# A change to a kernel

A Trainium2 kernel in raw Bass. Each change is traced through the code before it is run; then its result is given, and at the end why.

## The inputs

From the reference program:

~~~python
kernel_name = 'mk_macaron_d1_jaxref_r8_67ffb7'
~~~

The reference program's inputs, by name, type and shape:

~~~text
L0_attn_x: float32 [8, 256, 128]
L0_attn_W_in: float32 [128, 512]
L0_attn_conv_w: float32 [256, 1, 4]
L0_attn_conv_b: float32 [256]
L0_attn_A_log: float32 [16]
L0_attn_D: float32 [256]
L0_attn_W_x: float32 [256, 96]
L0_attn_W_dt: float32 [64, 256]
L0_attn_b_dt: float32 [256]
L0_attn_W_out: float32 [256, 128]
L0_ffn_ln1_g: float32 [128]
L0_ffn_ln1_b: float32 [128]
L0_ffn_attn_w: float32 [128, 128]
L0_ffn_ln2_g: float32 [128]
L0_ffn_ln2_b: float32 [128]
L0_ffn_gate_w: float32 [8, 128]
L0_ffn_gate_proj: float32 [8, 512, 128]
L0_ffn_up_proj: float32 [8, 512, 128]
L0_ffn_down_proj: float32 [8, 128, 512]
~~~

## The kernel

This version passes the check below. Parts that the changes do not touch are left out, as marked.

~~~python
from contextlib import ExitStack
import concourse.bass as bass
from concourse import mybir
ALU = mybir.AluOpType
ACT = mybir.ActivationFunctionType
F32 = mybir.dt.float32
BF16 = mybir.dt.bfloat16
U32 = mybir.dt.uint32
P = 128
D = 128
NT = 16
GT = 4
NG = NT // GT
GW = GT * P
NE = 8
FI = 512
NI = FI // P
DI = 256
NH = DI // P
NB = 8
L = 256
GB = GW // L
NS = 16
# ... lines 24 to 30 stand in the diff
    with ctx:
        def sb(name, shape, dt=F32):
            return ctx.enter_context(nc.sbuf_tensor(name, shape, dt))
        def sem(name):
            return ctx.enter_context(nc.semaphore(name))
        bank = ctx.enter_context(nc.psum_tensor("bank", [P, 8, 512], F32))
        x = sb("x", [P, NT, D])
        normed = sb("normed", [P, NT, D])
        x0 = sb("x0", [P, NT, D])
        hid = sb("hid", [P, NT, D])
        aT = sb("aT", [P, NT * P])
        tT = sb("tT", [P, NT * P])
        gate_w = sb("gate_w", [P, NE, FI])
        up_w = sb("up_w", [P, NE, FI])
        down_w = sb("down_w", [P, NE, NI, D])
        attn_w = sb("attn_w", [P, D])
        router_w = sb("router_w", [P, NE])
        ln_cols = sb("ln_cols", [P, 4])
        ident = sb("ident", [P, P])
        iota8 = sb("iota8", [P, NE])
        eps = sb("eps", [P, 1])
        stats = sb("stats", [P, NT, 6])
        mv = sb("mv", [P, NT, 2])
        std = sb("std", [P, NT])
        rstd = sb("rstd", [P, NT])
        logits = sb("logits", [P, NT, NE])
        top = sb("top", [P, NT, 8])
        topi = sb("topi", [P, NT, 8], U32)
        topf = sb("topf", [P, NT, 2])
# ... lines 60 to 68 stand in the diff
        w_in = sb("w_in", [P, 2 * DI])
        conv_w = sb("conv_w", [P, NH, KC])
        cols = sb("cols", [P, 3, NH])
        w_dtlr = sb("w_dtlr", [P, NH, DR])
        w_bc = sb("w_bc", [P, NH, 3 * 2 * NS])
        w_dt = sb("w_dt", [DR, DI])
        w_out = sb("w_out", [P, NH, D])
        a_col = sb("a_col", [P, NS])
        u_raw = sb("u_raw", [P, NH, NB, L + KC - 1])
        dt = u_raw[:].rearrange("p h b l -> p (h b l)")[:, 0:NH * NB * L].rearrange("p (h b l) -> p h b l", h=NH, b=NB)
# ... lines 79 to 85 stand in the diff
        sel = sb("sel", [96, 2 * NS, P], BF16)
        sp_relu, sp_tmp = sg, act
        sp_exp = aT[:, 0:2 * GW].rearrange("p (s n) -> p s n", s=2)
        sp_ln = aT[:, 2 * GW:4 * GW].rearrange("p (s n) -> p s n", s=2)
        yg = aT[:, 0:NH * GW].rearrange("p (s n) -> p s n", s=NH)
        def scan_buffer(t):
            return t[:].rearrange("p a b -> p (a b)").rearrange("p (s n) -> p s n", s=2)
        decay = scan_buffer(normed)
# ... lines 94 to 99 stand in the diff
        dve_step = sem("dve_step"); act_step = sem("act_step")
        var_ready = sem("var_ready"); std_ready = sem("std_ready"); normed_ready = sem("normed_ready")
# ... lines 102 to 116 stand in the diff
        block = ctx.enter_context(nc.Block())
        LN_RUNS = 2 + 2 + 1 + 2
        FFN_LN = [[0, 1, 2], [4, 5, 6]]
        MAMBA_LN = 3
        TURN = {1: 0, 2: 1, 3: 2, 5: 3, 6: 4}
        @block.sync
        def _(sp):
            sp.dma_start(x[:], a["x"].rearrange("(t p) d -> p t d", p=P)).then_inc(x_in, 16)
            sp.dma_start(ln_cols[:], a["ln_cols"]).then_inc(small_in, 16)
            sp.dma_start(attn_w[:], a["attn_w"]).then_inc(small_in, 16)
            sp.dma_start(router_w[:], a["router_w"]).then_inc(small_in, 16)
            sp.dma_start(gate_w[:], a["gate_w"]).then_inc(big_in, 16)
            sp.dma_start(up_w[:], a["up_w"]).then_inc(big_in, 16)
            sp.dma_start(down_w[:], a["down_w"]).then_inc(big_in, 16)
            sp.dma_start(w_in[:], a["w_in"]).then_inc(mamba_in, 16)
            sp.dma_start(conv_w[:], a["conv_w"]).then_inc(mamba_in, 16)
            sp.dma_start(cols[:], a["cols"]).then_inc(mamba_in, 16)
            sp.dma_start(w_dtlr[:], a["w_dtlr"]).then_inc(mamba_in, 16)
            sp.dma_start(w_bc[:], a["w_bc"]).then_inc(mamba_in, 16)
# ... lines 136 to 145 stand in the diff
            g.memset(ident[:], 0.0).then_inc(pool_step, 1)
            g.memset(sel[:], 0.0).then_inc(pool_step, 1)
# ... lines 148 to 154 stand in the diff
                ins = g.affine_select(out=sel[:], in_=sel[:], compare_op=ALU.not_equal, fill=1.0, base=-32 * part,
# ... lines 156 to 181 stand in the diff
                e, l, r, t = sp_exp[:, s, :], sp_ln[:, s, :], sp_relu[:, s, :], sp_tmp[:, s, :]
                d = dt[:, h, GB * gq:GB * (gq + 1), :].rearrange("p b l -> p (b l)")
                uq = u[:, h, GB * gq:GB * (gq + 1), :].rearrange("p b l -> p (b l)")
                pool.wait_ge(sp_ready, q + 1)
                for ins in (lambda: g.tensor_scalar(t, e, 1.0, 1.0, ALU.add, ALU.subtract),
                            lambda: g.tensor_tensor(t, e, t, ALU.subtract),
                            lambda: g.tensor_tensor(t, t, l, ALU.add),
                            lambda: g.tensor_tensor(d, t, r, ALU.add)):
                    ins().then_inc(pool_step, 1)
# ... lines 191 to 197 stand in the diff
            def std_of(k):
                eng.wait_ge(var_ready, k + 1)
                s.activation(std[:], mv[:, :, 1], ACT.Sqrt, bias=eps[:, 0:1]).then_inc(std_ready, 1)
            def turned_out(k, dst, scale, bias):
                for g in range(NG):
                    n = NG * TURN[k] + g
                    eng.wait_ge(turned, n + 1)
                    s.activation(dst[:, bass.ts(g, GW)], bank[:, n % 2, :], ACT.Identity, bias=bias, scale=scale)\
                        .then_inc(turned_used, 1)
            def ffn(r):
                base = STEPS * r
                std_of(FFN_LN[r][0])
                std_of(FFN_LN[r][1])
                turned_out(FFN_LN[r][1], aT, ln_cols[:, 0:1], ln_cols[:, 1:2])
                std_of(FFN_LN[r][2])
                turned_out(FFN_LN[r][2], tT, ln_cols[:, 2:3], ln_cols[:, 3:4])
                eng.wait_ge(gap_ready, r + 1)
                s.activation(ew[:], gap[:], ACT.Exp).then_inc(ew_ready, 1)
                def silu(n, p):
                    eng.wait_ge(gu_ready, n + 1)
                    eng.wait_ge(mul_done, n + 1)
                    s.activation(sg[:, p, :], bank[:, p, :], ACT.Silu).then_inc(silu_done, 1)
                def evac(n, p):
# ... lines 221 to 240 stand in the diff
            eng.wait_ge(mamba_in, MAMBA_LOADS)
            for g in range(NG):
                eng.wait_ge(uz_ready, g + 1)
                for h in range(NH):
                    s.activation(u_raw[:, h, GB * g:GB * (g + 1), KC - 1:],
                                 bank[:, 4 + h, :].rearrange("p (b l) -> p b l", l=L), ACT.Copy)
                    s.activation(u[:, h, GB * g:GB * (g + 1), :].rearrange("p b l -> p (b l)"), bank[:, 4 + h, :],
                                 ACT.Identity, bias=cols[:, 0, h:h + 1], scale=conv_w[:, h, KC - 1:KC])
                for h in range(NH):
                    ins = s.activation(zs[:, h, bass.ts(g, GW)], bank[:, 6 + h, :], ACT.Silu)
                ins.then_inc(uz_used, 1)
            for h in range(NH):
                eng.wait_ge(conv_done, h + 1)
                uh = u[:, h, :, :].rearrange("p b l -> p (b l)")
                s.activation(uh, uh, ACT.Silu).then_inc(u_ready, 1)
            s.activation(a_col[:], a_col[:], ACT.Exp).then_inc(act_step, 1)
            eng.wait_ge(act_step, 1)
            s.activation(a_col[:], a_col[:], ACT.Copy, scale=-1.0).then_inc(act_step, 1)
            for g in range(NG):
                eng.wait_ge(bcx_ready, g + 1)
                s.activation(dtlr[:, bass.ts(g, GW)], bank[0:DR, g % 2, :], ACT.Copy).then_inc(dtlr_ready, 1)
            for q in range(NG * NH):
                h = q % NH
                p = q % 2
                eng.wait_ge(dtx_ready, q + 1)
                if q >= 2:
                    eng.wait_ge(dt_ready, q - 1)
                x_in_bank = bank[:, 4 + q % 4, :]
                s.activation(sp_exp[:, p, :], x_in_bank, ACT.Abs, bias=cols[:, 2, h:h + 1]).then_inc(act_step, 1)
                s.activation(sp_relu[:, p, :], x_in_bank, ACT.Relu, bias=cols[:, 2, h:h + 1]).then_inc(dtx_used, 1)
                eng.wait_ge(act_step, 2 * q + 3)
                s.activation(sp_exp[:, p, :], sp_exp[:, p, :], ACT.Exp, scale=-1.0).then_inc(act_step, 1)
                eng.wait_ge(act_step, 2 * q + 4)
                s.activation(sp_ln[:, p, :], sp_exp[:, p, :], ACT.Ln, bias=1.0).then_inc(sp_ready, 1)
            eng.wait_ge(zero_ready, 1)
            eng.wait_ge(dt_ready, NG * NH)
            eng.sem_inc(decay_ready, AHEAD)
            decay_v = decay.rearrange("p s (h b l) -> p s h b l", h=NH, b=GB)
            with eng.Fori(0, NG) as c:
                for n in range(NS):
                    m = c * NS + n
                    eng.wait_ge(scan_done, m + 1)
                    eng.sem_inc(decay_begun, 1)
                    for h in range(NH):
                        ins = s.activation(decay_v[:, n % 2, h, :, 1:L], dt[:, h, bass.ts(c, GB), 1:L],
                                           ACT.Exp, scale=a_col[:, n:n + 1])
# ... lines 287 to 289 left out
        def _(pe):
            t = nc.tensor
            def turn_group(k, g):
                n = NG * TURN[k] + g
                pe.wait_ge(normed_ready, n + 1)
                if n >= 2:
                    pe.wait_ge(turned_used, n - 1)
                for i in range(GT):
                    ins = t.transpose(bank[:, n % 2, bass.ts(i, P)], normed[:, GT * g + i, :], ident[:])
                ins.then_inc(turned, 1)
            def ffn(r):
                base = STEPS * r
                k1, k2 = FFN_LN[r][1:]
                for g in range(NG):
                    turn_group(k1, g)
                    n = NG * r + g
                    pe.wait_ge(turned_used, NG * TURN[k1] + g + 1)
                    if n >= 2:
                        pe.wait_ge(attn_used, n - 1)
                    for i in range(GT):
                        ins = t.matmul(bank[:, 2 + g % 2, bass.ts(i, P)], aT[:, bass.ts(GT * g + i, P)], attn_w[:],
                                       start=True, stop=True)
                    ins.then_inc(attn_ready, 1)
                for g in range(NG):
                    turn_group(k2, g)
                    pe.wait_ge(turned_used, NG * TURN[k2] + g + 1)
                    for i in range(GT):
                        j = GT * g + i
# ... lines 318 to 370 stand in the diff
            ffn(0)
            for g in range(NG):
                turn_group(MAMBA_LN, g)
            pe.wait_ge(mamba_in, MAMBA_LOADS)
            for g in range(NG):
                pe.wait_ge(turned_used, NG * TURN[MAMBA_LN] + g + 1)
                if g == 0:
                    pe.wait_ge(x_ready, 1)
                else:
                    pe.wait_ge(uz_used, g)
                for q in range(2 * NH):
                    ins = t.matmul(bank[:, 4 + q, :], w_in[:, bass.ts(q, P)], aT[:, bass.ts(g, GW)], start=True, stop=True)
                ins.then_inc(uz_ready, 1)
            pe.wait_ge(u_ready, NH)
            for g in range(NG):
# ... lines 386 to 388 left out
                for h in range(NH):
                    t.matmul(bank[0:DR, g % 2, :], w_dtlr[:, h, :], u[:, h, GB * g:GB * (g + 1), :].rearrange("p b l -> p (b l)"),
                             start=(h == 0), stop=(h == NH - 1))
                for h in range(NH):
                    ins = t.matmul(bank[0:96, 2 + g % 2, :], w_bc[:, h, :], u[:, h, GB * g:GB * (g + 1), :].rearrange("p b l -> p (b l)"),
                                   start=(h == 0), stop=(h == NH - 1))
                ins.then_inc(bcx_ready, 1)
            pe.wait_ge(uz_used, NG)
            for q in range(NG * NH):
# ... lines 398 to 400 left out
                t.matmul(bank[:, 4 + q % 4, :], w_dt[:, bass.ts(q % NH, P)], dtlr[:, bass.ts(q // NH, GW)],
                         start=True, stop=True).then_inc(dtx_ready, 1)
            pe.wait_ge(bc_split, NG)
            pe.wait_ge(dtx_used, NG * NH)
            pe.sem_inc(bc_ready, AHEAD)
            pe.sem_inc(y_added, AHEAD)
            with pe.Fori(0, NG) as c:
                def spread(n):
                    m = c * NS + n
                    pe.wait_ge(read_done, m + 1)
                    t.matmul(bank[:, n % 2, :], sel[:, n, :], bc_hi[:, bass.ts(c, GW)], start=True, stop=True)
                    t.matmul(bank[:, 2 + n % 2, :], sel[:, NS + n, :], bc_hi[:, bass.ts(c, GW)], start=True, stop=True)\
# ... lines 413 to 415 left out
                for n in range(NS):
                    m = c * NS + n
                    pe.wait_ge(read_done, m + 1 + AHEAD)
                    if n == 0:
                        pe.wait_ge(y_used, c + 1)
                    for h in range(NH):
                        ins = t.matmul(bank[:, 4 + h, :], ident[:], read[:, n % 2, bass.ts(h, GW)],
# ... lines 423 to 427 left out
                for i in range(GT):
                    for h in range(NH):
                        ins = t.matmul(bank[:, 6, bass.ts(i, P)], yg[:, h, bass.ts(i, P)], w_out[:, h, :],
# ... lines 431 to 434 left out
        def _(dve):
            v = nc.vector
            count = [0]
            def settle(ins):
                count[0] += 1
                ins.then_inc(dve_step, 1)
                dve.wait_ge(dve_step, count[0])
            def layer_norm(k, src, dst):
                for j in range(NT):
                    ins = v.bn_stats(stats[:, j, :], src[:, j, :])
                settle(ins)
# ... lines 446 to 449 left out
                settle(v.reciprocal(rstd[:], std[:]))
                for j in range(NT):
                    ins = v.tensor_scalar(dst[:, j, :], src[:, j, :], mv[:, j, 0:1], rstd[:, j:j + 1],
                                          ALU.subtract, ALU.mult)
                    if k in TURN and j % GT == GT - 1:
                        ins.then_inc(normed_ready, 1)
                if k not in TURN:
                    settle(ins)
            def ffn(r):
                base = STEPS * r
                k0, k1, k2 = FFN_LN[r]
                layer_norm(k0, x, x0)
                layer_norm(k1, x0, normed)
                for g in range(NG):
                    dve.wait_ge(attn_ready, NG * r + g + 1)
                    ins = v.tensor_tensor(hid[:, GT * g:GT * (g + 1), :],
                                          bank[:, 2 + g % 2, :].rearrange("p (t d) -> p t d", d=D),
                                          x0[:, GT * g:GT * (g + 1), :], ALU.add)
                    ins.then_inc(attn_used, 1)
                dve.wait_ge(attn_used, NG * (r + 1))
                layer_norm(k2, hid, normed)
                dve.wait_ge(logits_ready, r + 1)
                settle(v.tensor_copy(logits[:].rearrange("p t e -> p (t e)"), bank[:, 7, 0:NT * NE]))
                for j in range(NT):
                    ins = v.max(top[:, j, :], logits[:, j, :])
                settle(ins)
                v.tensor_tensor(gap[:], top[:, :, 1], top[:, :, 0], ALU.subtract).then_inc(gap_ready, 1)
                for j in range(NT):
                    ins = v.max_index(topi[:, j, :], top[:, j, :], logits[:, j, :])
                settle(ins)
                settle(v.tensor_copy(topf[:], topi[:, :, 0:2]))
                dve.wait_ge(ew_ready, r + 1)
                settle(v.tensor_scalar(w[:, 1, :], ew[:], 1.0, None, ALU.add))
# ... lines 483 to 520 stand in the diff
            dve.wait_ge(uz_used, NG)
            for h in range(NH):
                for k in range(KC - 1):
                    ins = v.scalar_tensor_tensor(out=u[:, h, :, :], in0=u_raw[:, h, :, k:k + L], scalar=conv_w[:, h, k:k + 1],
                                                 in1=u[:, h, :, :], op0=ALU.mult, op1=ALU.add)
                    if k < KC - 2:
                        settle(ins)
                ins.then_inc(conv_done, 1)
            for g in range(NG):
                hi = bc_hi[:, bass.ts(g, GW)]
                src = bank[0:96, 2 + g % 2, :]
                dve.wait_ge(bcx_ready, g + 1)
                settle(v.tensor_copy(hi, src))
                settle(v.tensor_tensor(bc_r1, src, hi, ALU.subtract))
                settle(v.tensor_copy(bc_mid[:], bc_r1))
                settle(v.tensor_tensor(bc_r2, bc_r1, bc_mid[:], ALU.subtract))
                v.tensor_copy(hi[32:64, :], bc_mid[32:64, :])
                v.tensor_copy(hi[64:96, :], bc_r2[64:96, :]).then_inc(bc_split, 1)
            dve.wait_ge(dt_ready, NG * NH)
            dve.sem_inc(scan_done, AHEAD)
            dve.sem_inc(read_done, AHEAD)
            dve.sem_inc(y_used, 1)
            wide = [P, NH, GW]
            with dve.Fori(0, NG) as c:
                def drive_of(n):
                    m = c * NS + n
                    dve.wait_ge(bc_ready, m + 1 + AHEAD)
                    v.tensor_tensor(drive[:, n % 2, :].rearrange("p (h t) -> p h t", h=NH), dtu[:, :, bass.ts(c, GW)],
                                    bank[:, n % 2, :].unsqueeze(1).to_broadcast(wide), ALU.mult).then_inc(drive_done, 1)
                drive_of(0)
                for n in range(NS):
                    m = c * NS + n
                    dve.wait_ge(decay_ready, m + 1 + AHEAD)
                    dve.wait_ge(drive_done, m + 1)
                    v.tensor_tensor_scan(out=state[:, n % 2, :], data0=decay[:, n % 2, :], data1=drive[:, n % 2, :],
                                         initial=0.0, op0=ALU.mult, op1=ALU.add).then_inc(scan_done, 1)
                    if n + 1 < NS:
                        drive_of(n + 1)
                    dve.wait_ge(scan_done, m + 1 + AHEAD)
                    dve.wait_ge(y_added, m + 1)
                    v.tensor_tensor(read[:, n % 2, :].rearrange("p (h t) -> p h t", h=NH),
                                    state[:, n % 2, :].rearrange("p (h t) -> p h t", h=NH),
                                    bank[:, 2 + n % 2, :].unsqueeze(1).to_broadcast(wide), ALU.mult).then_inc(read_done, 1)
                dve.wait_ge(y_added, c * NS + (NS + AHEAD))
                for h in range(NH):
                    uc = u[:, h, bass.ts(c, GB), :].rearrange("p b l -> p (b l)")
                    ins = v.scalar_tensor_tensor(out=yg[:, h, :], in0=uc, scalar=cols[:, 1, h:h + 1],
                                                 in1=bank[:, 4 + h, :], op0=ALU.mult, op1=ALU.add)
                ins.then_inc(y_used, 1)
                dve.wait_ge(y_used, c + 2)
                v.tensor_tensor(yg, yg, zs[:, :, bass.ts(c, GW)], ALU.mult).then_inc(yg_ready, 1)
                dve.wait_ge(proj_ready, c + 1)
                xc = x[:, bass.ts(c, GT), :].rearrange("p t d -> p (t d)")
                v.tensor_tensor(xc, bank[:, 6, :], xc, ALU.add).then_inc(x_added, 1)
            dve.wait_ge(x_added, NG)
            dve.sem_inc(x_ready, 1)
            ffn(1)
def kernel(**inputs):
# ... lines 579 to 581 left out
    def of(name):
        return np.asarray(inputs["L0_" + name])
    wx = of("attn_W_x").reshape(NH, P, DR + 2 * NS).transpose(1, 0, 2)
    arrays = {
        "x": of("attn_x").reshape(NT * P, D),
        "ln_cols": np.stack([of("ffn_ln1_g"), of("ffn_ln1_b"), of("ffn_ln2_g"), of("ffn_ln2_b")], axis=1),
        "attn_w": of("ffn_attn_w").T,
        "router_w": of("ffn_gate_w").T,
        "gate_w": of("ffn_gate_proj").transpose(2, 0, 1),
        "up_w": of("ffn_up_proj").transpose(2, 0, 1),
        "down_w": of("ffn_down_proj").reshape(NE, D, NI, P).transpose(3, 0, 2, 1),
        "w_in": of("attn_W_in"),
        "conv_w": of("attn_conv_w").reshape(NH, P, KC).transpose(1, 0, 2),
        "cols": np.stack([of("attn_conv_b"), of("attn_D"), of("attn_b_dt")]).reshape(3, NH, P).transpose(2, 0, 1),
        "w_dtlr": wx[:, :, 0:DR],
        "w_bc": np.concatenate([wx[:, :, DR:]] * 3, axis=2),
        "w_dt": of("attn_W_dt"),
        "w_out": of("attn_W_out").reshape(NH, P, D).transpose(1, 0, 2),
        "A_log": of("attn_A_log"),
# ... lines 601 to 603 left out
    aps = {k[3:]: nc.dram_tensor(k, v.shape, mybir.dt.from_np(v.dtype), kind="ExternalInput").ap()
           for k, v in arrays.items()}
    out = nc.dram_tensor("out", (NT * P, D), F32, kind="ExternalOutput").ap()
    macaron(nc, aps, out)
    r = run_bass_kernel_spmd(nc, [arrays], core_ids=[0])
    return r.results[0]["out"].reshape(NB, L, D)
~~~

## The check

Each version is built for the chip and then run in the instruction-level simulator with its race detector on. The run must end, and the outputs must be finite and agree with the reference within bounds. A version can fail by a data race, a semaphore race, a deadlock, NaN or inf, wrong values, a read of memory that it has not written, or a refusal by the build. The simulator fills memory that was never written with NaN and refuses most reads of bytes that still belong to an earlier tile. The race detector takes semaphore waits and drains, with what follows from them, as order. Queue order serves between TensorE's matmuls and transposes, except in the row-tile case below; on another engine it does not order a compute instruction's write after an earlier compute instruction's read, whatever the distance. It also counts as data races, when nothing orders them, two engines on one PSUM bank and 32-partition quadrant, reads included; two matmuls from different row tiles of one tiling mode into one bank and quadrant; and two Pool instructions in which different Q7 cores both read or both write the same 16 partitions, the cores being counted from each operand's start partition. A wait on an engine's compute instruction covers its earlier compute instructions. Most reads of SBUF or PSUM bytes last written under another tensor's name are refused, padding included.

## Change 1, to the kernel above

~~~diff
--- before.py
+++ after.py
@@ -24,7 +24,11 @@
 DR = 64
 KC = 4
 EPS = 1e-5
-STEPS = NT * NE
+TOPK = 2
+NA = TOPK * NT
+RING = 4
+STEPS = -(-((TOPK * NT * P - NE) // P + NE) // RING) * RING
+NOWHERE = TOPK * NT * P
 AHEAD = 2
 def macaron(nc, a, out):
     ctx = ExitStack()
@@ -60,9 +64,34 @@
         gap = sb("gap", [P, NT])
         ew = sb("ew", [P, NT])
         w = sb("w", [P, 2, NT])
-        pick = sb("pick", [P, NT, NE])
-        comb = sb("comb", [P, NT, NE])
+        rows = sb("rows", [P, RING, D])
         tile = sb("tile", [P, 2, P])
+        y_row = sb("y_row", [P, RING, D])
+        upper = sb("upper", [P, P])
+        ones = sb("ones", [P, P])
+        iota_lane = sb("iota_lane", [P, P])
+        lane = sb("lane", [P, 1])
+        hot = sb("hot", [P, TOPK, NT, NE])
+        both = sb("both", [P, NT, NE])
+        tot = sb("tot", [P, NE, NT])
+        incl = sb("incl", [P, NE, NT])
+        keep = sb("keep", [P, NE, NT])
+        over = sb("over", [P, NE, NT])
+        e_tiles = sb("e_tiles", [P, NE])
+        e_end = sb("e_end", [P, NE])
+        e_base = sb("e_base", [P, NE])
+        slot = sb("slot", [P, NA])
+        slot_i = sb("slot_i", [P, 3, NA], U32)
+        slot_f = sb("slot_f", [P, 2, NA])
+        found = sb("found", [P, 3, STEPS])
+        dest_f = sb("dest_f", [P, STEPS])
+        dest = sb("dest", [P, STEPS], U32)
+        source = sb("source", [P, STEPS], U32)
+        dest_now = sb("dest_now", [P, RING], U32)
+        source_now = sb("source_now", [P, RING], U32)
+        past = sb("past", [P, STEPS, NE])
+        expert_f = sb("expert_f", [P, STEPS])
+        expert = sb("expert", [P, STEPS], mybir.dt.int32)
         sg = sb("sg", [P, 2, FI])
         act = sb("act", [P, 2, FI])
         actT = sb("actT", [P, 2, FI])
@@ -79,7 +108,10 @@
         u = sb("u", [P, NH, NB, L])
         zs = sb("zs", [P, NH, NT * P])
         dtu = sb("dtu", [P, NH, NT * P])
-        dtlr = sb("dtlr", [DR, NT * P])
+        dtlr = tT[0:DR, :]
+        hots = dtu[:].rearrange("p h n -> p (h n)").bitcast(BF16)
+        low_hot = hots[:, 0:NA * P].rearrange("p (c n) -> p c n", c=NA)
+        high_hot = hots[:, NA * P:NA * (P + 3 * STEPS)].rearrange("p (c a n) -> p c a n", c=NA, a=3)
         bc_hi = sb("bc_hi", [96, NT * P], BF16)
         bc_mid = sb("bc_mid", [96, GW], BF16)
         bc_r1, bc_r2 = actT[0:96, 0, :], actT[0:96, 1, :]
@@ -94,6 +126,15 @@
         drive = scan_buffer(x0)
         state = scan_buffer(hid)
         read = tT[:].rearrange("p (s n) -> p s n", s=2)
+        t_rows = nc.dram_tensor("t_rows", [NT * P, D], F32, kind="Internal").ap()
+        y_rows = nc.dram_tensor("y_rows", [TOPK * NT * P, D], F32, kind="Internal").ap()
+        t_out = sem("t_out")
+        gathered = [sem(f"gathered{b}") for b in range(RING)]
+        y_sent = [sem(f"y_sent{b}") for b in range(RING)]
+        y_back = [sem(f"y_back{g}") for g in range(NG)]
+        both_ready = sem("both_ready"); ranks_ready = sem("ranks_ready"); hot_ready = sem("hot_ready")
+        found_ready = sem("found_ready"); plan_ready = sem("plan_ready")
+        in_turned = sem("in_turned"); in_taken = sem("in_taken"); y_taken = sem("y_taken")
         x_in = sem("x_in"); small_in = sem("small_in"); big_in = sem("big_in"); mamba_in = sem("mamba_in")
         out_sent = sem("out_sent")
         consts = sem("consts"); pool_step = sem("pool_step")
@@ -102,15 +143,15 @@
         turned = sem("turned"); turned_used = sem("turned_used")
         attn_ready = sem("attn_ready"); attn_used = sem("attn_used")
         logits_ready = sem("logits_ready"); gap_ready = sem("gap_ready"); ew_ready = sem("ew_ready")
-        tile_ready = sem("tile_ready"); gu_ready = sem("gu_ready"); silu_done = sem("silu_done")
+        gu_ready = sem("gu_ready"); silu_done = sem("silu_done")
         mul_done = sem("mul_done"); turn_done = sem("turn_done"); evac_done = sem("evac_done")
-        down_done = sem("down_done"); acc_done = sem("acc_done")
+        down_done = sem("down_done")
         x_ready = sem("x_ready")
         uz_ready = sem("uz_ready"); uz_used = sem("uz_used")
         conv_done = sem("conv_done"); u_ready = sem("u_ready")
         bcx_ready = sem("bcx_ready"); bc_split = sem("bc_split"); dtlr_ready = sem("dtlr_ready")
         dtx_ready = sem("dtx_ready"); dtx_used = sem("dtx_used"); sp_ready = sem("sp_ready"); x_added = sem("x_added")
-        dt_ready = sem("dt_ready"); zero_ready = sem("zero_ready"); decay_begun = sem("decay_begun")
+        dt_ready = sem("dt_ready"); zero_ready = sem("zero_ready"); index_ready = sem("index_ready"); decay_begun = sem("decay_begun")
         bc_ready = sem("bc_ready"); decay_ready = sem("decay_ready"); drive_done = sem("drive_done")
         scan_done = sem("scan_done"); read_done = sem("read_done"); y_added = sem("y_added")
         yg_ready = sem("yg_ready"); y_used = sem("y_used"); proj_ready = sem("proj_ready")
@@ -136,10 +177,20 @@
             sp.dma_start(w_dt[:], a["w_dt"]).then_inc(mamba_in, 16)
             sp.dma_start(w_out[:], a["w_out"]).then_inc(mamba_in, 16)
             sp.dma_start(a_col[:], a["A_log"].partition_broadcast(P)).then_inc(mamba_in, 16)
+            for r in range(2):
+                sp.wait_ge(normed_ready, NG * (TURN[FFN_LN[r][2]] + 1))
+                sp.dma_start(t_rows.rearrange("(t p) d -> p t d", p=P), normed[:]).then_inc(t_out, 16)
+                for b in range(RING):
+                    sp.wait_ge(y_sent[b], 16 + 16 * (r + 1) * STEPS // RING)
+                y_view = y_rows.rearrange("(k g t p) d -> g k p t d", k=TOPK, g=NG, p=P)
+                for g in range(NG):
+                    for k, dst in ((0, normed), (1, x0)):
+                        sp.dma_start(dst[:, GT * g:GT * (g + 1), :], y_view[g, k]).then_inc(y_back[g], 16)
             sp.wait_ge(x_ready, 3)
             sp.dma_start(out.rearrange("(t p) d -> p t d", p=P), x[:]).then_inc(out_sent, 16)
             sp.wait_ge(out_sent, 16)
         MAMBA_LOADS = 16 * 8
+        CONSTS = 10
         @block.gpsimd
         def _(pool):
             g = nc.gpsimd
@@ -148,7 +199,15 @@
             g.memset(eps[:], EPS).then_inc(consts, 1)
             g.iota(iota8[:], [[1, NE]], base=0, channel_multiplier=0, allow_small_or_imprecise_dtypes=True).then_inc(consts, 1)
             g.memset(u_raw[:, :, :, 0:KC - 1], 0.0).then_inc(consts, 1)
-            pool.wait_ge(pool_step, 2)
+            g.memset(ones[:], 1.0).then_inc(consts, 1)
+            g.memset(upper[:], 1.0).then_inc(pool_step, 1)
+            g.memset(keep[:], 1.0).then_inc(pool_step, 1)
+            g.iota(iota_lane[:], [[1, P]], base=0, channel_multiplier=0, allow_small_or_imprecise_dtypes=True).then_inc(consts, 1)
+            g.iota(lane[:], [[0, 1]], base=0, channel_multiplier=1, allow_small_or_imprecise_dtypes=True).then_inc(consts, 1)
+            pool.wait_ge(pool_step, 4)
+            g.memset(keep[:, :, 0:1], 0.0).then_inc(consts, 1)
+            g.affine_select(out=upper[:], in_=upper[:], compare_op=ALU.is_gt, fill=0.0, base=0,
+                            pattern=[[1, P]], channel_multiplier=-1).then_inc(consts, 1)
             g.affine_select(out=ident[:], in_=ident[:], compare_op=ALU.not_equal, fill=1.0, base=0,
                             pattern=[[-1, P]], channel_multiplier=1).then_inc(consts, 1)
             for part in range(3):
@@ -156,26 +215,46 @@
                                       pattern=[[-1, 2 * NS], [0, P]], channel_multiplier=1)
                 if part < 2:
                     ins.then_inc(pool_step, 1)
-                    pool.wait_ge(pool_step, 3 + part)
+                    pool.wait_ge(pool_step, 5 + part)
                 else:
                     ins.then_inc(consts, 1)
-            def token_tiles(r):
+            def gather_and_scatter(r):
                 base = STEPS * r
-                def copy(t, parity, free):
-                    if free is not None:
-                        pool.wait_ge(gu_ready, free)
-                    g.tensor_copy(tile[:, parity, :], tT[:, bass.ts(t, P)]).then_inc(tile_ready, 1)
-                pool.wait_ge(turned_used, NG * (TURN[FFN_LN[r][2]] + 1))
-                for t in range(2):
-                    copy(t, t, base - NE * (2 - t) + NE if r else None)
-                with pool.Fori(1, NT // 2) as tt:
-                    for k in range(2):
-                        copy(2 * tt + k, k, (2 * tt + k) * NE + (base - NE))
-            token_tiles(0)
+                def gather(b):
+                    g.indirect_dma_start(out=rows[:, b, :], out_offset=None, in_=t_rows,
+                                         in_offset=bass.IndirectOffsetOnAxis(ap=source_now[:, b:b + 1], axis=0),
+                                         bounds_check=NT * P - 1, oob_is_err=False).then_inc(gathered[b], 16)
+                def scatter(n, b):
+                    pool.wait_ge(y_taken, n + (base + 2))
+                    g.indirect_dma_start(out=y_rows, out_offset=bass.IndirectOffsetOnAxis(ap=dest_now[:, b:b + 1], axis=0),
+                                         in_=y_row[:, b, :], in_offset=None,
+                                         bounds_check=NOWHERE - 1, oob_is_err=False).then_inc(y_sent[b], 16)
+                def index(of, now, n, b):
+                    g.tensor_copy(now[:, b:b + 1], of[:, bass.ds(n, 1)]).then_inc(index_ready, 1)
+                pool.wait_ge(plan_ready, r + 1)
+                pool.wait_ge(t_out, 16 * (r + 1))
+                for b in range(RING):
+                    index(source, source_now, b, b)
+                    pool.wait_ge(index_ready, 2 * base + b + 1)
+                    gather(b)
+                with pool.Fori(0, STEPS // RING - 1) as q:
+                    for b in range(RING):
+                        n = q * RING + b
+                        index(source, source_now, n + RING, b)
+                        index(dest, dest_now, n, b)
+                        pool.wait_ge(index_ready, n * 2 + (2 * base + RING + 2))
+                        pool.wait_ge(in_turned, n + (base + 1))
+                        gather(b)
+                        scatter(n, b)
+                for b in range(RING):
+                    n = STEPS - RING + b
+                    index(dest, dest_now, n, b)
+                    pool.wait_ge(index_ready, 2 * base + STEPS + n + 1)
+                    scatter(n, b)
+            gather_and_scatter(0)
             pool.wait_ge(turned, NG * (TURN[MAMBA_LN] + 1))
             g.memset(decay.rearrange("p s (b l) -> p s b l", l=L)[:, :, :, 0:1], 0.0).then_inc(zero_ready, 1)
-            steps = 2
-            steps = 4
+            steps = 6
             for q in range(NG * NH):
                 gq, h = q // NH, q % NH
                 s = q % 2
@@ -191,7 +270,7 @@
                     steps += 1
                     pool.wait_ge(pool_step, steps)
                 g.tensor_tensor(dtu[:, h, bass.ts(gq, GW)], d, uq, ALU.mult).then_inc(dt_ready, 1)
-            token_tiles(1)
+            gather_and_scatter(1)
         @block.scalar
         def _(eng):
             s = nc.scalar
@@ -221,20 +300,30 @@
                     eng.wait_ge(turn_done, n + 1 + AHEAD)
                     eng.wait_ge(down_done, n + 1)
                     s.activation(actT[:, p, :], bank[:, 4 + p, :], ACT.Copy).then_inc(evac_done, 1)
+                def take_in(n, p):
+                    eng.wait_ge(in_turned, n + 1)
+                    s.activation(tile[:, p, :], bank[:, 7, 0:P], ACT.Identity, bias=ln_cols[:, 3:4], scale=ln_cols[:, 2:3])\
+                        .then_inc(in_taken, 1)
+                def step(n, k, ahead=2):
+                    if ahead > 0:
+                        silu(n + 1, (k + 1) % 2)
+                    if ahead > 1:
+                        take_in(n + 2, k % 2)
+                    evac(n, k % 2)
+                take_in(base, 0)
+                take_in(base + 1, 1)
                 silu(base, 0)
-                with eng.Fori(0, NT - 1) as j:
-                    for k in range(NE):
-                        silu(j * NE + (base + k + 1), (k + 1) % 2)
-                        evac(j * NE + (base + k), k % 2)
-                for k in range(NE):
-                    n = base + STEPS - NE + k
-                    if k < NE - 1:
-                        silu(n + 1, (k + 1) % 2)
-                    evac(n, k % 2)
-            eng.wait_ge(consts, 5)
+                step(base, 0)
+                with eng.Fori(0, STEPS // RING - 1) as q:
+                    for k in range(1, RING + 1):
+                        step(q * RING + (base + k), k)
+                for k in range(1, RING):
+                    step(base + STEPS - RING + k, k, RING - 1 - k)
+            eng.wait_ge(consts, CONSTS)
             eng.wait_ge(small_in, 16 * 3)
             eng.sem_inc(silu_done, AHEAD)
             eng.sem_inc(evac_done, AHEAD)
+            eng.sem_inc(in_taken, 1)
             ffn(0)
             std_of(MAMBA_LN)
             turned_out(MAMBA_LN, aT, 1.0, 0.0)
@@ -318,53 +407,67 @@
                         ins = t.matmul(bank[:, 7, bass.ts(j, NE)], tT[:, bass.ts(j, P)], router_w[:],
                                        start=True, stop=True)
                 ins.then_inc(logits_ready, 1)
-                pe.wait_ge(gap_ready, r + 1)
-                def gate_up(n, p, e, q):
-                    if e == 0:
-                        pe.wait_ge(tile_ready, q)
+                pe.wait_ge(both_ready, r + 1)
+                pe_flat = both[:].rearrange("p t e -> p (t e)")
+                t.matmul(bank[:, 6, 0:NT * NE], upper[:], pe_flat, start=True, stop=True)
+                t.matmul(bank[:, 6, 128:128 + NT * NE], ones[:], pe_flat, start=True, stop=True).then_inc(ranks_ready, 1)
+                pe.wait_ge(hot_ready, r + 1)
+                for c in range(NA):
+                    ins = t.matmul(bank[:, 7, 0:3 * STEPS], low_hot[:, c, :],
+                                   high_hot[:, c, :, :].rearrange("p a n -> p (a n)"), start=(c == 0), stop=(c == NA - 1))
+                ins.then_inc(found_ready, 1)
+                def turn_in(n, k, turn):
+                    pe.wait_ge(gathered[k % RING], turn)
+                    pe.wait_ge(in_taken, n + 1)
+                    t.transpose(bank[:, 7, 0:P], rows[:, k % RING, :], ident[:]).then_inc(in_turned, 1)
+                def gate_up(n, k, m):
+                    e = pe.value_load(expert[0:1, bass.ds(m, 1)], min_val=0, max_val=NE - 1)
+                    pe.wait_ge(in_taken, n + 1 + 1)
                     pe.wait_ge(silu_done, n + 1)
                     pe.wait_ge(mul_done, n + 1)
-                    t.matmul(bank[:, p, :], tile[:, q_parity(q), :], gate_w[:, e, :], start=True, stop=True)
-                    t.matmul(bank[:, 2 + p, :], tile[:, q_parity(q), :], up_w[:, e, :], start=True, stop=True)\
-                        .then_inc(gu_ready, 1)
-                parity_of = {}
-                def q_parity(q):
-                    return parity_of["now"]
+                    t.matmul(bank[:, k % 2, :], tile[:, k % 2, :], gate_w[:, bass.ds(e, 1), :].rearrange("p a n -> p (a n)"),
+                             start=True, stop=True)
+                    t.matmul(bank[:, 2 + k % 2, :], tile[:, k % 2, :], up_w[:, bass.ds(e, 1), :].rearrange("p a n -> p (a n)"),
+                             start=True, stop=True).then_inc(gu_ready, 1)
                 def turn(n, p):
                     pe.wait_ge(mul_done, n + 1 + AHEAD)
                     pe.wait_ge(evac_done, n + 1)
                     for i in range(NI):
                         ins = t.transpose(bank[:, 4 + p, bass.ts(i, P)], act[:, p, bass.ts(i, P)], ident[:])
                     ins.then_inc(turn_done, 1)
-                def down(n, p, e):
+                def down(n, p, m):
+                    e = pe.value_load(expert[0:1, bass.ds(m, 1)], min_val=0, max_val=NE - 1)
                     pe.wait_ge(evac_done, n + 1 + AHEAD)
-                    pe.wait_ge(acc_done, n + 1)
+                    pe.wait_ge(y_taken, n + 1)
                     for i in range(NI):
-                        ins = t.matmul(bank[:, 6 + p, 0:D], actT[:, p, bass.ts(i, P)], down_w[:, e, i, :],
+                        ins = t.matmul(bank[:, 6, 0:D], actT[:, p, bass.ts(i, P)],
+                                       down_w[:, bass.ds(e, 1), i, :].rearrange("p a n -> p (a n)"),
                                        start=(i == 0), stop=(i == NI - 1))
                     ins.then_inc(down_done, 1)
-                def step(n, k, tiles, first=False, last=False):
-                    k1 = k + 1
-                    if not last:
-                        parity_of["now"] = (k1 // NE) % 2
-                        gate_up(n + 1, k1 % 2, k1 % NE, tiles(k1 // NE))
+                def step(m, k, turns, ahead=2, first=False):
+                    n = m + base
+                    if ahead > 0:
+                        gate_up(n + 1, k + 1, m + 1)
                     turn(n, k % 2)
+                    if ahead > 1:
+                        turn_in(n + 2, k + 2, turns((k + 2) // RING))
                     if not first:
-                        down(n - 1, (k - 1) % 2, (k - 1) % NE)
+                        down(n - 1, (k - 1) % 2, m - 1)
+                pe.wait_ge(plan_ready, r + 1)
                 pe.wait_ge(big_in, 16 * 3)
-                t0 = NT * r
-                parity_of["now"] = 0
-                gate_up(base, 0, 0, t0 + 1)
-                for k in range(NE):
-                    step(base + k, k, lambda d: t0 + d + 1, first=(k == 0))
-                with pe.Fori(0, NT // 2 - 1) as jj:
-                    for k in range(NE, 3 * NE):
-                        step(jj * (2 * NE) + (base + k), k, lambda d: jj * 2 + (t0 + d + 1))
-                for k in range(NE):
-                    kk = STEPS - NE + k
-                    step(base + kk, kk, lambda d: t0 + d + 1, last=(k == NE - 1))
-                down(base + STEPS - 1, (STEPS - 1) % 2, NE - 1)
-            pe.wait_ge(consts, 5)
+                t0 = 16 * (base // RING)
+                turn_in(base, 0, t0 + 16)
+                turn_in(base + 1, 1, t0 + 16)
+                gate_up(base, 0, 0)
+                step(0, 0, lambda d: t0 + 16 * d + 16, first=True)
+                with pe.Fori(0, STEPS // RING - 1) as q:
+                    for k in range(1, RING + 1):
+                        step(q * RING + k, k, lambda d: q * 16 + (t0 + 16 * d + 16))
+                for k in range(1, RING):
+                    m = STEPS - RING + k
+                    step(m, m, lambda d: t0 + 16 * d + 16, ahead=RING - 1 - k)
+                down(base + STEPS - 1, (STEPS - 1) % 2, STEPS - 1)
+            pe.wait_ge(consts, CONSTS)
             pe.wait_ge(small_in, 16 * 3)
             pe.sem_inc(turn_done, AHEAD)
             pe.sem_inc(down_done, AHEAD)
@@ -483,38 +586,94 @@
                 settle(v.reciprocal(w[:, 0, :], w[:, 1, :]))
                 settle(v.tensor_tensor(w[:, 1, :], w[:, 0, :], ew[:], ALU.mult))
                 full = [P, NT, NE]
-                for k, dst in ((0, comb), (1, pick)):
-                    settle(v.tensor_tensor(dst[:], iota8[:].unsqueeze(1).to_broadcast(full),
+                for k in range(TOPK):
+                    settle(v.tensor_tensor(hot[:, k], iota8[:].unsqueeze(1).to_broadcast(full),
                                            topf[:, :, k:k + 1].to_broadcast(full), ALU.is_equal))
-                    settle(v.tensor_tensor(dst[:], dst[:], w[:, k, :].unsqueeze(2).to_broadcast(full), ALU.mult))
-                settle(v.tensor_tensor(comb[:], comb[:], pick[:], ALU.add))
+                v.tensor_tensor(both[:], hot[:, 0], hot[:, 1], ALU.add).then_inc(both_ready, 1)
+                dve.wait_ge(ranks_ready, r + 1)
+                settle(v.tensor_copy(tot[:], bank[:, 6, 128:128 + NT * NE].rearrange("p (t e) -> p e t", e=NE)))
+                flat = [t[:].rearrange("p e t -> p (e t)") for t in (keep, tot, incl)]
+                settle(v.tensor_tensor_scan(out=flat[2], data0=flat[0], data1=flat[1], initial=0.0,
+                                            op0=ALU.mult, op1=ALU.add))
+                settle(v.tensor_scalar(over[:], iota_lane[:, 0:NT].unsqueeze(1).to_broadcast([P, NE, NT]), float(P), None, ALU.mult))
+                settle(v.tensor_tensor(over[:], incl[:, :, NT - 1:NT].to_broadcast([P, NE, NT]), over[:], ALU.is_gt))
+                settle(v.tensor_reduce(e_tiles[:], over[:], mybir.AxisListType.X, ALU.add))
+                settle(v.tensor_tensor_scan(out=e_end[:], data0=ones[:, 0:NE], data1=e_tiles[:], initial=0.0,
+                                            op0=ALU.mult, op1=ALU.add))
+                settle(v.tensor_tensor(e_base[:], e_end[:], e_tiles[:], ALU.subtract))
+                settle(v.tensor_scalar(e_base[:], e_base[:], float(P), None, ALU.mult))
+                settle(v.tensor_tensor(incl[:], incl[:], tot[:], ALU.subtract))
+                settle(v.tensor_tensor(incl[:], incl[:], e_base[:].unsqueeze(2).to_broadcast([P, NE, NT]), ALU.add))
+                place = both[:]
+                settle(v.tensor_tensor(place, bank[:, 6, 0:NT * NE].rearrange("p (t e) -> p t e", e=NE),
+                                       incl[:].rearrange("p e t -> p t e"), ALU.add))
+                for k in range(TOPK):
+                    settle(v.tensor_tensor(hot[:, k], hot[:, k], place, ALU.mult))
+                settle(v.tensor_reduce(slot[:], hot[:].rearrange("p k t e -> p (k t) e"), mybir.AxisListType.X, ALU.add))
+                settle(v.tensor_copy(slot_i[:, 0, :], slot[:]))
+                v.tensor_scalar(slot_i[:, 1, :], slot_i[:, 0, :], P - 1, None, ALU.bitwise_and)
+                settle(v.tensor_scalar(slot_i[:, 2, :], slot_i[:, 0, :], P.bit_length() - 1, None, ALU.logical_shift_right))
+                settle(v.tensor_copy(slot_f[:], slot_i[:, 1:3, :]))
+                v.tensor_tensor(low_hot, iota_lane[:].unsqueeze(1).to_broadcast([P, NA, P]),
+                                slot_f[:, 0, :].unsqueeze(2).to_broadcast([P, NA, P]), ALU.is_equal)
+                settle(v.tensor_tensor(high_hot[:, :, 0, :], iota_lane[:, 0:STEPS].unsqueeze(1).to_broadcast([P, NA, STEPS]),
+                                       slot_f[:, 1, :].unsqueeze(2).to_broadcast([P, NA, STEPS]), ALU.is_equal))
+                v.tensor_scalar(high_hot[:, :, 1, :], high_hot[:, :, 0, :], lane[:, 0:1], None, ALU.mult)
+                v.tensor_tensor(high_hot[:, :, 2, :], high_hot[:, :, 0, :],
+                                iota_lane[:, 0:NA].unsqueeze(2).to_broadcast([P, NA, STEPS]), ALU.mult).then_inc(hot_ready, 1)
+                wide = [P, STEPS, NE]
+                settle(v.tensor_tensor(past[:], e_end[:].unsqueeze(1).to_broadcast(wide),
+                                       iota_lane[:, 0:STEPS].unsqueeze(2).to_broadcast(wide), ALU.is_le))
+                settle(v.tensor_reduce(expert_f[:], past[:], mybir.AxisListType.X, ALU.add))
+                settle(v.tensor_scalar(expert_f[:], expert_f[:], float(NE - 1), None, ALU.min))
+                v.tensor_copy(expert[:], expert_f[:])
+                dve.wait_ge(found_ready, r + 1)
+                settle(v.tensor_copy(found[:].rearrange("p a n -> p (a n)"), bank[:, 7, 0:3 * STEPS]))
+                settle(v.scalar_tensor_tensor(out=dest_f[:], in0=found[:, 2, :], scalar=float(P), in1=found[:, 1, :],
+                                              op0=ALU.mult, op1=ALU.add))
+                settle(v.tensor_copy(dest[:], dest_f[:]))
+                settle(v.tensor_scalar(source[:], dest[:], NT * P - 1, None, ALU.bitwise_and))
+                settle(v.tensor_scalar(found[:, 0, :], found[:, 0, :], -float(NOWHERE), float(NOWHERE), ALU.mult, ALU.add))
+                settle(v.tensor_tensor(dest_f[:], dest_f[:], found[:, 0, :], ALU.add))
+                v.tensor_copy(dest[:], dest_f[:]).then_inc(plan_ready, 1)
                 def mul(n, p):
                     dve.wait_ge(silu_done, n + 1 + AHEAD)
                     dve.wait_ge(turn_done, n + 1)
                     v.tensor_tensor(act[:, p, :], bank[:, 2 + p, :], sg[:, p, :], ALU.mult).then_inc(mul_done, 1)
-                def acc(n, p, j, e):
+                def take(n, k, turn):
+                    dve.wait_ge(y_sent[k % RING], turn)
                     dve.wait_ge(down_done, n + 1 + AHEAD)
-                    dve.wait_ge(acc_done, n + AHEAD)
-                    v.scalar_tensor_tensor(out=hid[:, j, :], in0=bank[:, 6 + p, 0:D], scalar=comb[:, j, e:e + 1],
-                                           in1=hid[:, j, :], op0=ALU.mult, op1=ALU.add).then_inc(acc_done, 1)
-                for k in range(NE):
-                    mul(base + k, k % 2)
-                    if k >= 2:
-                        acc(base + k - 2, k % 2, 0, k - 2)
-                with dve.Fori(1, NT) as j:
-                    jm = j - 1
-                    for k in range(NE):
-                        mul(j * NE + (base + k), k % 2)
-                        acc(j * NE + (base + k - 2), k % 2, j if k >= 2 else jm, (k - 2) % NE)
-                for k in range(NE, NE + 2):
-                    acc(base + STEPS - NE + k - 2, k % 2, NT - 1, k - 2)
-                dve.wait_ge(acc_done, base + STEPS + AHEAD)
-                settle(v.scalar_tensor_tensor(out=x[:], in0=hid[:], scalar=0.5, in1=x[:], op0=ALU.mult, op1=ALU.add))
+                    v.tensor_copy(y_row[:, k % RING, :], bank[:, 6, 0:D]).then_inc(y_taken, 1)
+                def step(n, k, turns, first=False):
+                    mul(n, k % 2)
+                    if not first:
+                        take(n - 1, k - 1, turns((k - 1) // RING))
+                t0 = 16 * (base // RING)
+                step(base, 0, None, first=True)
+                with dve.Fori(0, STEPS // RING - 1) as q:
+                    for k in range(1, RING + 1):
+                        step(q * RING + (base + k), k, lambda d: q * 16 + (t0 + 16 * d + 16))
+                for k in range(STEPS - RING + 1, STEPS):
+                    step(base + k, k, lambda d: t0 + 16 * d + 16)
+                take(base + STEPS - 1, STEPS - 1, t0 + 16 * ((STEPS - 1) // RING) + 16)
+                for g in range(NG):
+                    dve.wait_ge(y_back[g], 16 * TOPK * (r + 1))
+                    for k, src in ((0, normed), (1, x0)):
+                        for j in range(GT * g, GT * (g + 1)):
+                            ins = v.scalar_tensor_tensor(out=hid[:, j, :], in0=src[:, j, :], scalar=w[:, k, j:j + 1],
+                                                         in1=hid[:, j, :], op0=ALU.mult, op1=ALU.add)
+                        settle(ins)
+                    now = slice(GT * g, GT * (g + 1))
+                    ins = v.scalar_tensor_tensor(out=x[:, now, :], in0=hid[:, now, :], scalar=0.5, in1=x[:, now, :],
+                                                 op0=ALU.mult, op1=ALU.add)
+                settle(ins)
                 dve.sem_inc(x_ready, 1)
             dve.wait_ge(x_in, 16)
-            dve.wait_ge(consts, 5)
+            dve.wait_ge(consts, CONSTS)
             dve.sem_inc(mul_done, AHEAD)
-            dve.sem_inc(acc_done, AHEAD)
+            dve.sem_inc(y_taken, 1)
+            for b in range(RING):
+                dve.sem_inc(y_sent[b], 16)
             ffn(0)
             layer_norm(MAMBA_LN, x, normed)
             dve.wait_ge(mamba_in, MAMBA_LOADS)
~~~

### Trace

1. The hunks, in order.
   - Constants: TOPK=2, NA=32, RING=4, STEPS=40 ((4096-8)//128=31, +8=39, rounded up to a multiple of 4), NOWHERE=4096.
   - Buffers: `pick`/`comb` go; `rows`, `y_row`, `upper`, `ones`, the plan tensors and the index columns arrive.
   - Aliases: `dtlr` becomes `tT[0:DR]`; `low_hot`/`high_hot` lie over `dtu`.
   - DRAM `t_rows`, `y_rows`; new semaphores; `tile_ready`, `acc_done` go.
   - SP: stores `normed`, later loads `y_rows` into `normed` and `x0`.
   - Pool: constants, `gather_and_scatter`. ACT: `take_in`. PE: ranks, found, `turn_in`, expert loads, `down` in bank 6. DVE: routing plan, `take`, combine.

2. Does SBUF fit? In bytes per partition:
   - x, normed, x0, hid 32768; aT, tT 16384; expert weights 49152: 98304.
   - attn_w through eps 1108; stats through topf 2304; gap, ew, w 256: 101972.
   - rows through lane 6660: 108632. hot through slot_f 4448: 113080. found through expert 2592: 115672.
   - sg, act, actT 12288: 127960. w_in through a_col 5496: 133456. u_raw 16576; u, zs, dtu 49152: 199184.
   - bc_hi, bc_mid 5120; sel 8192: 212496.
   The usable space is about 208 KiB. Rounding small tensors to 32 bytes adds about 112, giving 212608. It fits, with little room.

3. Do the constants count right? `consts` increments: eps, iota8, u_raw, ones, iota_lane, lane, keep, upper, ident, sel. That is 10, equal to `CONSTS`. `pool_step` has four memsets before `wait_ge(pool_step, 4)`, so all four overwritten buffers are settled. The sel parts wait 5 and 6, and `steps = 6` follows.

4. Is the plan right? `upper` keeps m-p>0, so bank 6 columns 0:128 hold the number of earlier lanes and columns 128:256 the totals. The scan restarts where `keep` is 0. `over` counts t with total > 128t, which is the ceiling, at most 16. `e_base` times 128 plus exclusive rank gives the slot. Low 7 bits name the lane, the rest the step, at most 38 of 40. In `found`, products are lane ≤127 and c ≤31, exact in bf16. `dest` = 128c+p, and c=16k+t matches `y_view`'s `(k g t p)`. Empty slots give 0+4096, above `NOWHERE - 1`, while `source` was masked earlier to 0..2047. So every gather is in bounds and all 4096 rows of `y_rows` get written.

5. Hot space: 32*(128+120)=7936 bf16 elements against dtu's 8192, same tensor name. Pool writes `dtu` later, after `plan_ready`, which follows `found_ready`. In round 1 DVE rewrites it after `drive_done` waits covered its reads.

6. Banks 6 and 7. The logits copy from bank 7 is settled before `both_ready`; found matmuls wait for `hot_ready`; `turn_in` waits for `plan_ready`, after DVE's bank 7 copy. Bank 6 rank columns are read before `hot_ready`. Both rank matmuls carry `start=True` but neither is continued, and the Trainium skill's PSUM page says only bits are cleared, not data. No clash.

7. `turn_in` and `take_in`. `in_taken` starts at 1. `turn_in(0)` waits 1, `take_in(0)` makes 2, `turn_in(1)` waits 2, `gate_up(0)` waits 2. Mid loop, m=6 (q=1, k=2): `turn_in(8)` waits gathered[0] ≥ 16+32=48, the third gather. Tail m=37: `turn_in(39)` waits gathered[3] ≥ 160, the tenth. Round 1 starts at in_taken 41 against wait 41, and t0=160. Tile reuse: `take_in(n+2)` follows `silu(n+1)`, whose `gu_ready` n+2 covers `gate_up(n)`.

8. Single bank 6 for `down`. `y_taken` starts at 1; `down(n)` waits n+1, hence `take(n-1)`. `take(n)` waits down_done n+3, initial 2 plus n+1. Scatter n waits n+base+2. `actT` reuse: evac(n) waits down_done n+1, which is down(n-2). The chain holds.

9. Can the ring deadlock? `take(n)` needs `down(n)`, in PE step n+1 behind `turn_in(n+3)`. Pool issued gather n+3 in trip n-1, before `scatter(n-1)`; its gather n+4 needs in_turned n+1. ACT's `take_in(n+2)` needs PE's turn_in of the same step, itself needing take_in(n+1), already past. Progress closes.

10. y_sent: initial 16. Take for step 5 waits 32, meaning the scatter of step 1 is done. Step 39 waits t0+144+16=160: initial plus nine scatters. SP waits 176 and 336. Round 1 first take waits 176. `y_back[g]` reaches 32 then 64, as waited.

11. index_ready: priming gives 4; trip n waits 2n+6 after two more copies; the tail waits 40+n+1, e.g. n=36: 77 = 4+72+1. Round total is 80 = 2*base for round 1. Correct.

12. Could an index column be overwritten too early? `index(source, source_now, n + RING, b)` precedes the `in_turned` wait, and `dest_now` is rewritten before y_sent for step n-4 is known. DMA completion therefore does not protect the columns. The reader of the offsets is the descriptor generation; the Trainium skill's DMA page says SWDGE descriptors are computed on GpSimd's Q7 cores. Taken as Pool work, it is covered: Pool waits on `index_ready` of copies issued after that DMA (trips n-3 to n-1), and a wait covers earlier instructions. If a checker charges the offset read to the DMA until completion, this is a race. This remains the main uncertainty.

13. Overlapping scatters hit distinct rows, since slots are a permutation; padding is skipped. `rows[:, b]` waits for in_turned, `y_row` for y_sent.

14. SP and aliases. The store waits normed_ready 8 and 20, the totals for TURN 1 and 4. Loads into `normed` and `x0` follow y_sent, hence t_out and all DVE and PE reads. `dtlr` in `tT`: the router reads are over before ACT writes it. Its PE reads precede `dtx_used`, and `read` is written only after `dt_ready`. The combine settles `hid` before `x` reads it; the last settle covers all x writes.

15. Expert loads: `expert` is copied before the `plan_ready` instruction on DVE, and PE waits for it. Values are clamped to 7. Rewriting in round 1 follows the final down_done.

16. Weighing: counts, banks, space and values all close. The riskiest access is the rewrite of `source_now`/`dest_now`, closed by `pool.wait_ge(index_ready, n * 2 + (2 * base + RING + 2))` if offsets are read on Pool. The forecast is a pass, with a data race as the alternative.

Verdict before the run: it passes the check (chance of passing: 66 in 100).

### Result

The version failed with a data race.

~~~text
RaceCondition: Single-core race (core 0)
WRITE(source_now) without proper synchronization with prior op READ(source_now) that updates gathered0 to 16, but this WRITE only waited on gathered0 >= 0.
Prior Instruction I-133 :  PL DMACopy out=[dt.float32@rows_set:[[512, 128], [1, 128]]] in=[dt.float32@t_rows_set:[[128, 2048], [1, 128]], dt.uint32@source_now_set:[[4, 128], [1, 1]], R[Pool_val_2047_131]] queue=qPoolDynamic mode=Copy oob_is_err=False cce_op=AluOpType.bypass single_packet=False ant_dge_precooked=False  update:S[gathered0]+=16
Current Instruction I-154 :  PL TensorCopy out=[dt.uint32@source_now_set:[[4, 128], [1, 1]]] in=[dt.uint32@source_set:R[Pool_tmp_161][[40, 128], [1, 1]]]  update:S[index_ready]++1
~~~

## Why change 1 failed

Another version passed the same check. Against the failing version (the hunks that bear on the fault; 4 others are left out):

~~~diff
--- before.py
+++ after.py
@@ -233,24 +234,33 @@
                     g.tensor_copy(now[:, b:b + 1], of[:, bass.ds(n, 1)]).then_inc(index_ready, 1)
                 pool.wait_ge(plan_ready, r + 1)
                 pool.wait_ge(t_out, 16 * (r + 1))
+                t0 = 16 * (base // RING)
                 for b in range(RING):
                     index(source, source_now, b, b)
                     pool.wait_ge(index_ready, 2 * base + b + 1)
                     gather(b)
-                with pool.Fori(0, STEPS // RING - 1) as q:
+                def turn(q, gather_more=True):
                     for b in range(RING):
                         n = q * RING + b
-                        index(source, source_now, n + RING, b)
+                        if gather_more:
+                            pool.wait_ge(gathered[b], q * 16 + (t0 + 16))
+                            index(source, source_now, n + RING, b)
+                        if not (r == 0 and isinstance(q, int) and q == 0):
+                            pool.wait_ge(y_sent[b], q * 16 + t0)
+                        pool.sem_inc(row_free, 1)
                         index(dest, dest_now, n, b)
-                        pool.wait_ge(index_ready, n * 2 + (2 * base + RING + 2))
-                        pool.wait_ge(in_turned, n + (base + 1))
-                        gather(b)
+                        if gather_more:
+                            pool.wait_ge(index_ready, n * 2 + (2 * base + RING + 2))
+                            pool.wait_ge(in_turned, n + (base + 1))
+                            pool.sem_inc(wait_carrier, 1)
+                            gather(b)
+                        else:
+                            pool.wait_ge(index_ready, n + (2 * base + STEPS + 1))
                         scatter(n, b)
-                for b in range(RING):
-                    n = STEPS - RING + b
-                    index(dest, dest_now, n, b)
-                    pool.wait_ge(index_ready, 2 * base + STEPS + n + 1)
-                    scatter(n, b)
+                turn(0)
+                with pool.Fori(1, STEPS // RING - 1) as q:
+                    turn(q)
+                turn(STEPS // RING - 1, gather_more=False)
             gather_and_scatter(0)
             pool.wait_ge(turned, NG * (TURN[MAMBA_LN] + 1))
             g.memset(decay.rearrange("p s (b l) -> p s b l", l=L)[:, :, :, 0:1], 0.0).then_inc(zero_ready, 1)
@@ -640,22 +650,21 @@
                     dve.wait_ge(silu_done, n + 1 + AHEAD)
                     dve.wait_ge(turn_done, n + 1)
                     v.tensor_tensor(act[:, p, :], bank[:, 2 + p, :], sg[:, p, :], ALU.mult).then_inc(mul_done, 1)
-                def take(n, k, turn):
-                    dve.wait_ge(y_sent[k % RING], turn)
+                def take(n, k):
+                    dve.wait_ge(row_free, n + 1)
                     dve.wait_ge(down_done, n + 1 + AHEAD)
                     v.tensor_copy(y_row[:, k % RING, :], bank[:, 6, 0:D]).then_inc(y_taken, 1)
-                def step(n, k, turns, first=False):
+                def step(n, k, first=False):
                     mul(n, k % 2)
                     if not first:
-                        take(n - 1, k - 1, turns((k - 1) // RING))
-                t0 = 16 * (base // RING)
-                step(base, 0, None, first=True)
+                        take(n - 1, k - 1)
+                step(base, 0, first=True)
                 with dve.Fori(0, STEPS // RING - 1) as q:
                     for k in range(1, RING + 1):
-                        step(q * RING + (base + k), k, lambda d: q * 16 + (t0 + 16 * d + 16))
+                        step(q * RING + (base + k), k)
                 for k in range(STEPS - RING + 1, STEPS):
-                    step(base + k, k, lambda d: t0 + 16 * d + 16)
-                take(base + STEPS - 1, STEPS - 1, t0 + 16 * ((STEPS - 1) // RING) + 16)
+                    step(base + k, k)
+                take(base + STEPS - 1, STEPS - 1)
                 for g in range(NG):
                     dve.wait_ge(y_back[g], 16 * TOPK * (r + 1))
                     for k, src in ((0, normed), (1, x0)):
~~~

The priming loop issues `gather(0)`, whose DMA reads its offsets from `source_now[:, 0:1]` and raises `gathered[0]` to 16. The first trip (n = 0, b = 0) then runs `index(source, source_now, n + RING, b)`, a Pool copy into that column. Since that gather, Pool has waited only on `index_ready`, which the copies raise. `pool.wait_ge(in_turned, n + (base + 1))` would imply the gather's end, because PE's `turn_in` waits on `gathered`, but it stands after the copy. Hence "only waited on gathered0 >= 0". For n ≥ 1 another wait already orders the pair: `scatter(n - 1, ...)` waits on `y_taken`, which reaches take n-1 and so `down(n-1)`, and PE issues that after `turn_in(n+2)`, past the wait for gather n. The uncovered copy into `source_now` is the one at n = 0 of each round.

The message supplies the deciding rule: a DMA reads its offset operand until its semaphore fires.

The repair puts `pool.wait_ge(gathered[b], q * 16 + (t0 + 16))` before the copy; for q = 0 in round 0 that is 16. It orders the pair really, not only for the checker. `pool.wait_ge(y_sent[b], q * 16 + t0)` does the same for `dest_now`, and `row_free` passes that order to DVE's `take`.

Harm on a chip is unclear. The Trainium skill's DMA page has Q7 cores generate SWDGE descriptors.

The trace in hindsight. Step 12 went wrong at the verdict. It saw that the copy stands before the `in_turned` wait, but its "DMA completion therefore does not protect the columns" is too broad: for `source_now` it holds only at n = 0, since from n = 1 the `y_taken` wait covers the gather, by the chain that step 9 had nearly written out. It then assumed that the offsets are "Taken as Pool work", covered by later `index_ready` waits. The offset column is an operand of an instruction that signals through `.then_inc(gathered[b], 16)`, so the printed code asked for a wait on that semaphore, or on `in_turned`, before the copy. Step 16 repeated the assumption.

The second suspicion in step 12, `dest_now`, has the same shape. Before copy n, Pool's `y_taken` wait reaches take n-1, whose own `y_sent` wait is for scatter n-5, not n-4. No message names that pair, so it is likely, not run. The passing version closes it with the `y_sent` wait.

Steps 2, 3 and 11 hold, with the 212496 bytes, `CONSTS` of 10, and the `index_ready` values.

To carry over. When an indirect DMA takes its offsets from a small reused SBUF column, treat that column as a DMA source: before the copy that overwrites it, look for a wait on that DMA's own semaphore, or on something that follows from it. A wait placed after the copy, or on a later compute instruction of the issuing engine, does not count for the checker.
